# A change to a kernel

A Trainium2 kernel in raw Bass. Each change is traced through the code before it is run; then its result is given, and at the end why.

## The inputs

From the reference program:

~~~python
kernel_name = 'mk_vit_tower_d2_tok_img768_r4_58d432'
~~~

The reference program's inputs, by name, type and shape:

~~~text
x: float32 [64, 3, 224, 224]
L0_tok_W: float32 [192, 768]
L0_tok_b: float32 [192]
L0_attn_ln_w: float32 [192]
L0_attn_w_comp: float32 [192, 128]
L0_attn_w_qkv: float32 [128, 576]
L0_attn_w_reso: float32 [128, 48]
L0_attn_qn_w: float32 [16]
L0_attn_kn_w: float32 [16]
L0_attn_w_outgate: float32 [128, 192]
L0_attn_head_decay: float32 [12]
L0_attn_temperature: float32 [1]
L0_attn_w_proj: float32 [192, 192]
L0_attn_memn_w: float32 [192]
L0_attn_ffn_ln_w: float32 [192]
L0_attn_w1: float32 [192, 512]
L0_attn_w2: float32 [192, 512]
L0_attn_w3: float32 [512, 192]
L0_ffn_ln1_g: float32 [192]
L0_ffn_ln1_b: float32 [192]
L0_ffn_W1: float32 [768, 192]
L0_ffn_b1: float32 [768]
L0_ffn_ln2_g: float32 [768]
L0_ffn_ln2_b: float32 [768]
L0_ffn_W2: float32 [192, 768]
L0_ffn_b2: float32 [192]
L0_ffn_sparsity: float32 []
L1_attn_Wq: float32 [192, 192]
L1_attn_bq: float32 [192]
L1_attn_Wk: float32 [192, 192]
L1_attn_bk: float32 [192]
L1_attn_Wv: float32 [192, 192]
L1_attn_bv: float32 [192]
L1_attn_Wout: float32 [192, 192]
L1_attn_bout: float32 [192]
L1_ffn_w1: float32 [768, 192]
L1_ffn_b1: float32 [768]
L1_ffn_alpha_w1: float32 [768]
L1_ffn_alpha_a1: float32 [192]
L1_ffn_w2: float32 [192, 768]
L1_ffn_b2: float32 [192]
L1_ffn_alpha_w2: float32 [192]
L1_ffn_alpha_a2: float32 [768]
~~~

## The kernel

This version passes the check below. Parts that the changes do not touch are left out, as marked.

~~~python
from contextlib import ExitStack
import numpy as np
import concourse.bass as bass
from concourse import mybir
F32 = mybir.dt.float32
BF16 = mybir.dt.bfloat16
I32 = mybir.dt.int32
ALU = mybir.AluOpType
ACT = mybir.ActivationFunctionType
X = mybir.AxisListType.X
IMAGES, CHANNELS, SIDE, GRID = 64, 3, 224, 14
PATCH = SIDE // GRID
TOKENS = GRID * GRID
D = 192
KT = 2
KP = D // KT
# ... lines 17 to 21 left out
GH = 512
GJ = GH // 128
# ... lines 24 to 31 left out
GROUP, GROUP_C, GROUP_P = 448, 4, 112
GROUPS = IMAGES * TOKENS // GROUP
FC = 128
FLAT = 2 * FC
# ... lines 36 to 60 left out
    end = items - (items - first) % 2
# ... lines 62 to 73 left out
    end = items - (items - first) % 2
# ... lines 75 to 109 left out
        bank = [psum(f"bank{i}") for i in range(8)]
# ... lines 111 to 130 left out
        def sb(name, shape, dt=F32):
            return ctx.enter_context(nc.sbuf_tensor(name, shape, dt))
        self.absw = sb("abs_w", [128, 2, N_W // 128])
        self.below = sb("below", [128, 2, N_W // 128], BF16)
        self.found = sb("found_bits", [128, 2], I32)
        self.trial = sb("trial_bits", [128, 2], I32)
        self.bit = sb("bit", [128, 2], I32)
        self.keep = sb("keep", [128, 2], I32)
        self.counts = sb("counts", [128, 2])
        self.rank = sb("rank", [128, 4])
        self.ones = sb("ones", [128, 128])
        self.counted = sem("quantile_counted")
        self.summed = sem("quantile_summed")
        self.kept = sem("quantile_bit_kept")
def phase_a(nc, t, dst, bank, sem, stored, quant):
    with ExitStack() as ctx:
        def sb(name, shape, dt=F32):
            return ctx.enter_context(nc.sbuf_tensor("a_" + name, shape, dt))
        def s(name):
            return sem("a_" + name)
        C, N2 = 2, FLAT
        ident = sb("ident", [128, 128])
        w_tok = sb("w_tok", [128, PIX_T, D])
        b_tok = sb("b_tok", [FC, D])
# ... lines 155 to 163 stand in the diff
        line = sb("line", [FC, 2 * TOKENS])
        line_i = sb("line_i", [FC, 2 * TOKENS], I32)
        at_query = sb("at_query", [FC, 2, C, FC])
        lane_i = sb("lane_i", [FC, 2], I32)
        lane = sb("lane", [FC, 2])
        marks = sb("marks", [FC, 2, 3, C])
        mask = sb("mask", [FC, 2, C, FC])
        kv = sb("kv", [128, C, HG, 4 * (DH + 1)])
        qk_w = sb("qk_w", [CH, 2, DH])
        causal = sb("causal", [FC, FC])
        diag = sb("diag", [128, 4, DH + 1])
        position = sb("position", [CH, C])
        decay = sb("decay", [CH, 3, H])
        df = sb("df", [CH, C, H])
        half_temp = sb("half_temp", [FC, 1])
        minus_one = sb("minus_one", [FC, 1])
        power = sb("power", [128, 2 * H])
        eps = sb("eps", [128, 4, 2 * H])
        pixels = sb("pixels", [128, 2, PIX_T, N2])
        h = sb("h", [FC, 2, C, D])
        stats = sb("stats", [FC, C, 6])
# ... lines 185 to 190 left out
        xn_t = sb("xn_t", [KP, KT, N2])
        lat_tanh = sb("lat_tanh", [LAT, N2])
        lat = sb("lat", [LAT, N2])
# ... lines 194 to 201 left out
        qk_e = sb("qk_e", [FC, C, 2 * H, DH])
        qk_f = sb("qk_f", [FC, 2, C, 2 * H, 2 * DH])
        reso = sb("reso", [FC, C, H, 4])
        gate_tanh = sb("gate_tanh", [FC, C, D])
        out_gate = sb("out_gate", [FC, 2, C, D])
        v_raw = sb("v_raw", [FC, C, H, DH])
        gate = sb("gate", [FC, 10, C * H])
        v_f = sb("v_f", [FC, 2, C, H, 2 * DH])
        qk_t = sb("qk_t", [128, 2, C, 2, HG, FC])
        scores = sb("scores", [FC, C, H, FC])
        state = sb("state", [128, 2, C, H, 2 * DH])
        sums_t = sb("sums_t", [128, C, HG * FC])
        den = sb("den", [FC, 2, C * H])
        o = sb("o", [FC, C, D])
        junk = sb("junk", [FC, 4, D])
        o_ms = sb("o_ms", [FC, C])
        o_r = sb("o_r", [FC, C])
        o_t = sb("o_t", [KP, KT, N2])
        attn = sb("attn", [FC, C, D])
        x1 = sb("x1", [FC, C, D])
        h_x0 = sb("h_x0", [FC, 2, C, D])
        h_x1 = sb("h_x1", [FC, 2, C, D])
# ... lines 224 to 230 stand in the diff
        h_new = sb("h_new", [FC, 2, C, D])
        def two_chunks(b):
            return b[:, 0:2 * D].rearrange("p (c d) -> p c d", c=C)
        tok_p, wp_p, down_p = two_chunks(bank[0]), two_chunks(bank[0]), two_chunks(bank[6])
        sum_p = bank[0][:, 2 * D:2 * D + 2]
        lat_p = bank[1][:LAT, 0:N2]
# ... lines 237 to 242 stand in the diff
        constants = s("constants_loaded")
        prepped = s("constants_prepared")
        pixels_in = [s(f"pixels_loaded_{i}") for i in range(2)]
        tok_done = s("tokens_embedded")
        h_ready = s("h_ready")
        mv_ready = s("ln_stats")
        ln_scaled = s("ln_scales")
        xn_ready = s("xn_ready")
        xt_done = s("xn_transposed")
        xt_copied = s("xn_t_ready")
        lat_done = s("latent_projected")
        lat_tanhed = s("latent_tanh")
        lat_ready = s("latent_ready")
        proj_done = s("latent_outputs")
        act_read = s("latent_outputs_read_by_act")
        sq_ready = s("qk_squares")
        scaled = s("qk_scales")
        qkn_ready = s("qk_normed")
        gate_ready = s("out_gate_ready")
        qkc_ready = s("qk_cos_part")
        qks_ready = s("qk_sin_part")
# ... lines 264 to 275 left out
        pv_done = s("attention_summed")
# ... lines 277 to 289 left out
        xft_done = s("xf_transposed")
        xft_copied = s("xf_t_ready")
        gu_done = s("gate_up_done")
        gu_tanhed = s("up_tanh")
        silu_ready = s("up_silu")
        gated_ready = s("gated_ready")
        down_done = s("down_done")
        hn_ready = s("h_new_ready")
        amp_ready = s("gate_amplitude")
        base_tanhed = s("base_gate_tanh")
        steps_p = Steps(s("steps_on_gpsimd"))
        steps_v = Steps(s("steps_on_vector"))
        prep_d = s("decay_on_vector")
        prep_p = s("prepare_on_gpsimd")
        prep_v = s("prepare_on_vector")
        prep_a = s("prepare_on_scalar")
        row_ready = s("position_rows_ready")
        row_stored = s("position_rows_stored")
        rows_loaded = [s(f"position_rows_loaded_{i}") for i in range(2)]
        marked = s("image_bounds_marked")
        mask_ready = s("mask_ready")
        inner_ready = s("features_of_the_carried_image")
        state_ready = s("states_ready")
        row_table = nc.dram_tensor("a_position_rows", (2, TOKENS, ROW), F32, kind="Internal").ap()
        window = row_table.rearrange("r l x -> (r l) x")
# ... lines 315 to 324 stand in the diff
            (diag[:], t["diag"]), (position[:], t["position"]),
            (decay[:, 0, :], t["head_decay"].partition_broadcast(CH)),
            (half_temp[:], t["temperature"].partition_broadcast(FC)),
            (quant.absw[:, 0, :], t["q_w1"]), (quant.absw[:, 1, :], t["q_w2"]),
            (quant.rank[:, 0:1], t["sparsity"].partition_broadcast(128)),
        ]
        block = ctx.enter_context(nc.Block())
        @block.sync
        def _(sp):
            with nc.allow_non_contiguous_dma(reason="small vectors by row"):
                for to, of in loads:
                    sp.dma_start(to, of).then_inc(constants, 16)
            flat_out = dst.rearrange("i n d -> (i n) d").rearrange("(t c p) d -> t p c d", p=FC, c=C)
            def body(s0, s1, s2, s3, s4):
                if s0:
                    n, p = s0
                    reuse(sp, tok_done, n)
                    to = 0
                    for image, at, count in image_runs((n - 1) * FLAT, FLAT, 3):
                        sp.dma_start(pixels[:, p, :, to:to + count], t["pixels"][image][:, :, at:at + count])\
                            .then_inc(pixels_in[p], 16)
# ... lines 346 to 350 left out
                        sp.wait_ge(prep_p, 13)
                        for r in range(2):
                            sp.dma_start(row_table[r].rearrange("(c p) x -> p c x", c=C), row[:]).then_inc(row_stored, 16)
                        sp.wait_ge(row_stored, 32)
                    reuse(sp, o_ready, n)
                    reuse(sp, vf_ready, n)
                    for c in range(C):
                        at = ((n - 1) * FLAT + c * FC) % TOKENS
                        sp.dma_start(rows_in[:, p, c, :], window[at:at + FC]).then_inc(rows_loaded[p], 16)
                        sp.dma_start(at_query[:, p, c, :], line[:, at:at + FC]).then_inc(rows_loaded[p], 16)
                if s4:
                    n, p = s4
                    sp.wait_ge(hn_ready, n)
                    sp.dma_start(flat_out[n - 1], h_new[:, p]).then_inc(stored[p], 16)
            unrolled(FLATS, 5, body)
            for p in range(2):
                sp.wait_ge(stored[p], 16 * of_parity(FLATS, p))
        @block.tensor
        def _(pe):
            def transpose4(to, of):
                for c in range(C):
# ... lines 372 to 386 stand in the diff
                        if c and g == 0:
                            pe.wait_ge(st_masked, (n - 1) * 8 + j + 1)
                        r = slice(32 * j, 32 * j + DH)
                        last = pe.matmul(bank[4 + j][:, g * FC:(g + 1) * FC],
                                         qk_t[r, p, c, 1, g, :], qk_t[r, p, c, 0, g, :], start=True, stop=True)
                        if g == HG - 1:
                            last.then_inc(st_done, 1)
            def project(c):
                pe.matmul(qkr_p[c][:, 0:432], lat[:, c * FC:(c + 1) * FC], w_lat[:, 0:432], start=True, stop=True)
                pe.matmul(vg_p[c][:, 0:384], lat[:, c * FC:(c + 1) * FC], w_lat[:, 432:816],
                          start=True, stop=True).then_inc(proj_done, 1)
            def attend(n, p, c):
                for g in range(HG):
                    for j in range(4):
                        pe.matmul(sums_p[c][32 * j:32 * j + 32, g * FC:(g + 1) * FC], v_f[:, p, c, 4 * g + j, :],
                                  scores[:, c, j * HG + g, :], start=(g == 0), stop=False, skip_group_check=True)
                for g in range(HG):
                    last = pe.matmul(sums_p[c][:, g * FC:(g + 1) * FC],
                                     state[:, p, c, 4 * g:4 * g + 4, :].rearrange("p a b -> p (a b)"),
                                     qk_t[:, p, c, 0, g, :], start=False, stop=True, skip_group_check=True)
                last.then_inc(sums_done, 1)
            def by_token(n, c):
                pe.wait_ge(sums_copied, (n - 1) * 2 + c + 1)
                for g in range(HG):
                    last = pe.transpose(sums_p[c][:, g * FC:(g + 1) * FC], sums_t[:, c, g * FC:(g + 1) * FC], ident[:])
                return last
            def body(s0, s1, s2, s3, early):
# ... lines 414 to 427 left out
                if s3:
                    pe.wait_ge(xft_copied, s3[0])
# ... lines 430 to 442 left out
                if s2:
                    n, p = s2
                    pe.wait_ge(vf_ready, n)
                    for c in range(C):
                        for g in range(HG):
                            last = pe.matmul(kv_p[:, c, g, :],
                                             qk_f[:, p, c, H + 4 * g:H + 4 * g + 4, :].rearrange("p a b -> p (a b)"),
                                             v_f[:, p, c, 4 * g:4 * g + 4, 0:DH + 1],
                                             start=True, stop=True)
                    last.then_inc(kv_done, 1)
                    all_scores(n, p, 1)
                    reuse(pe, state_ready, n, 1)
                    if s0:
                        pe.wait_ge(h_ready, s0[0])
                    attend(n, p, 0)
                if s1:
                    if s2:
                        pe.wait_ge(st_masked, (s2[0] - 1) * 8 + 6)
                    project(1)
                if s3:
                    n, p = s3
# ... lines 464 to 470 stand in the diff
                    pe.wait_ge(kv_masked, n)
# ... lines 472 to 495 stand in the diff
                    if s0:
                        pe.wait_ge(h_ready, s0[0])
                    for c in range(C):
                        for k in range(KT):
                            last = pe.matmul(wp_p[:, c, :], o_t[:, k, c * FC:(c + 1) * FC], w_proj[:, k, :],
                                             start=(k == 0), stop=(k == KT - 1))
                    last.then_inc(wp_done, 1)
                if s0:
                    n, p = s0
                    pe.wait_ge(xn_ready, n * 2)
                    transpose4(xt_p, xn).then_inc(xt_done, 1)
                if s1:
                    n, p = s1
                    pe.wait_ge(act_read, n * 2)
                    pe.wait_ge(gate_ready, n * 2)
                    for c in range(C):
                        pe.wait_ge(inner_ready, (n - 1) * 2 + c + 1)
                        for part, to in enumerate((qt_p[c], kt_p[c])):
                            for g in range(HG):
                                last = pe.transpose(to[:, g * FC:(g + 1) * FC],
                                                    qk_f[:, p, c, part * H + 4 * g:part * H + 4 * g + 4, :]
                                                    .rearrange("p a b -> p (a b)"), ident[:])
                            last.then_inc(qkt_done, 1)
                if s3 and early:
                    pe.wait_ge(quant.counted, s3[0])
                    if s2:
                        pe.wait_ge(attn_ready, s2[0])
                    pe.matmul(sum_p, quant.ones[:], quant.counts[:], start=True, stop=True).then_inc(quant.summed, 1)
                if s3:
                    n, p = s3
                    pe.wait_ge(gated_ready, n * GJ)
                    for c in range(C):
                        for j in range(GJ):
                            last = pe.matmul(down_p[:, c, :], gated[:, j, c * FC:(c + 1) * FC], w_down[:, j, :],
                                             start=(j == 0), stop=(j == GJ - 1))
                    last.then_inc(down_done, 1)
                if s2:
                    n, p = s2
# ... lines 534 to 540 stand in the diff
        def _(act):
            act.wait_ge(constants, 16 * len(loads))
            nc.scalar.activation(decay[:, 1, :], decay[:, 0, :], ACT.Exp, scale=-1.0).then_inc(prep_a, 1)
            act.wait_ge(prep_v, 1)
            nc.scalar.activation(decay[:, 0, :], decay[:, 1, :], ACT.Ln).then_inc(prep_a, 1)
            act.wait_ge(prep_a, 2)
            for c in range(C):
                nc.scalar.activation(df[:, c, :], decay[:, 0, :], ACT.Exp, scale=position[:, c:c + 1])\
                    .then_inc(prep_a, 1)
            nc.scalar.mul(w_lat[:], w_lat[:], 0.5).then_inc(prep_a, 1)
            nc.scalar.mul(w_down[:], w_down[:], 0.5).then_inc(prep_a, 1)
            act.wait_ge(prep_a, 6)
            nc.scalar.mul(half_temp[:], half_temp[:], 0.5).then_inc(prepped, 1)
            def tanh_up(n, j):
                act.wait_ge(gu_done, (n - 1) * GJ + j + 1)
                nc.scalar.activation(up_tanh[:, j, :], gu_p[j % 2][:, 0:N2], ACT.Tanh, scale=0.5)\
                    .then_inc(gu_tanhed, 1)
            def copy_sums(n, c):
                act.wait_ge(sums_done, (n - 1) * 2 + c + 1)
                nc.scalar.copy(sums_t[:, c, :], sums_p[c]).then_inc(sums_copied, 1)
            def body(s0, s1, s2, s3):
                if s1:
                    n, p = s1
                    act.wait_ge(lat_done, n)
                    nc.scalar.activation(lat_tanh[:], lat_p, ACT.Tanh, scale=0.5).then_inc(lat_tanhed, 1)
                    reuse(act, vf_ready, n, 1)
                    for c in range(C):
                        act.wait_ge(proj_done, (n - 1) * 2 + c + 1)
                        nc.scalar.activation(qk_sq[:, c, :], qkr_p[c][:, 0:384], ACT.Square).then_inc(sq_ready, 1)
                        nc.scalar.activation(gate_tanh[:, c, :], vg_p[c][:, D:2 * D], ACT.Tanh, scale=0.5)
                        nc.scalar.activation(reso[:, c].rearrange("p h f -> p (h f)"), qkr_p[c][:, 384:432],
                                             ACT.Tanh, scale=0.5)
                        nc.scalar.copy(v_raw[:, c].rearrange("p h e -> p (h e)"), vg_p[c][:, 0:D])\
                            .then_inc(act_read, 1)
                        if s2 and c == 0:
                            copy_sums(s2[0], 0)
                if s2 and not s1:
# ... lines 578 to 587 stand in the diff
                    for c in range(C):
                        last = nc.scalar.activation(junk[:, c], o[:, c, :], ACT.Square, accum_out=o_ms[:, c:c + 1])
                    last.then_inc(o_squared, 1)
                if s2:
                    act.wait_ge(ot_done, s2[0])
                    nc.scalar.copy(o_t[:], xt_p).then_inc(ot_copied, 1)
                if s3:
                    tanh_up(s3[0], 2)
                if s1:
                    n, p = s1
                    for c in range(C):
                        act.wait_ge(rope_ready, (n - 1) * 2 + c + 1)
                        nc.scalar.activation(qk_e[:, c], qk_x[:, c], ACT.Exp, bias=minus_one[:, 0:1]).then_inc(exp_ready, 1)
                if s3:
                    tanh_up(s3[0], 3)
                if s1:
                    n, p = s1
                    act.wait_ge(marked, n)
                    for c in range(C):
                        act.wait_ge(qkf_ready, (n - 1) * 2 + c + 1)
                        for part in range(2):
                            f = qk_f[:, p, c, part * H:part * H + H, :]
                            last = nc.scalar.activation(f[:, :, DH:2 * DH], f[:, :, 0:DH], ACT.Copy,
                                                        scale=marks[:, p, part, c:c + 1])
                        last.then_inc(inner_ready, 1)
                if s2:
                    n, p = s2
                    act.wait_ge(x1_ready, n)
                    for c in range(C):
                        last = nc.scalar.activation(junk[:, 2 + c], x1[:, c, :], ACT.Square, accum_out=x_ms[:, c:c + 1])
                    last.then_inc(x1_squared, 1)
                if s0:
                    n, p = s0
                    act.wait_ge(xt_done, n)
                    nc.scalar.copy(xn_t[:], xt_p).then_inc(xt_copied, 1)
                if s2:
                    n, p = s2
                    act.wait_ge(xr_ready, n)
                    for c in range(C):
                        last = nc.scalar.activation(xf[:, c, :], x1[:, c, :], ACT.Copy, scale=x_r[:, c:c + 1])
                    last.then_inc(xf_ready, 1)
                if s1:
                    n, p = s1
                    reuse(act, pv_done, n)
                    for c in range(C):
                        for part, of in enumerate((qt_p[c], kt_p[c])):
                            act.wait_ge(qkt_done, (n - 1) * 4 + 2 * c + part + 1)
                            nc.scalar.copy(qk_t[:, p, c, part].rearrange("p g n -> p (g n)"),
                                           of[:, 0:HG * FC]).then_inc(qkt_copied, 1)
                    act.wait_ge(amp_ready, n)
                    nc.scalar.activation(gate[:, 8, :], gate[:, 7, :], ACT.Tanh, scale=half_temp[:, 0:1])\
# ... lines 639 to 645 stand in the diff
            ts, tt = nc.gpsimd.tensor_scalar, nc.gpsimd.tensor_tensor
            def body(s0, s1, s2, s3):
                link = lambda ins: steps_p.link(pool, ins)
                steps_p.begin(pool)
                if s1:
                    n, p = s1
                    for c in range(C):
                        last = ts(x0[:, p, c, :], h[:, p, c, :], mv[:, p, c, 0:1], r_ln[:, p, c:c + 1],
                                  ALU.subtract, ALU.mult)
                    link(last)
                    tt(h_x0[:, p], h[:, p], x0[:, p], ALU.add).then_inc(hx0_ready, 1)
                if s0:
                    n, p = s0
                    pool.wait_ge(mv_ready, n)
                    var, r, rr = mv[:, p, :, 1], r_ln[:, p], r_rms[:, p]
                    link(tt(r, var, eps[:FC, 0, 0:C], ALU.add))
                    link(tt(r, r, power[:FC, 0:C], ALU.pow))
                    link(tt(rr, r, r, ALU.mult))
                    link(tt(rr, rr, var, ALU.mult))
                    link(ts(rr, rr, 1.0, EPS_RMS, ALU.mult, ALU.add))
                    link(tt(rr, rr, power[:FC, 0:C], ALU.pow))
# ... lines 667 to 681 left out
                def cos_part(n, p, c):
                    pool.wait_ge(qkn_ready, (n - 1) * 2 + c + 1)
                    for part in range(2):
                        hs = slice(part * H, part * H + H)
                        last = tt(qk_c[:, c, hs, :], qk_n[:, c, hs, :],
                                  rows_in[:, p, c, part * DH:(part + 1) * DH].unsqueeze(1)
                                  .broadcast_to([FC, H, DH]), ALU.mult)
# ... lines 689 to 701 left out
                if s2:
                    n, p = s2
                    pool.wait_ge(x1_squared, n)
                    link(tt(x_r[:], x_ms[:], eps[:FC, 2, 0:C], ALU.add))
                    tt(x_r[:], x_r[:], power[:FC, 0:C], ALU.pow).then_inc(xr_ready, 1)
                    reuse(pool, hn_ready, n)
                    tt(h_x1[:, p], h_x0[:, p], attn[:], ALU.add).then_inc(hx_ready, 1)
                if s1:
# ... lines 710 to 719 left out
                    reuse(pool, pv_done, n)
                    for c in range(C):
                        tt(v_f[:, p, c, :, 0:DH], v_raw[:, c],
                                  G[9][:, c * H:(c + 1) * H].unsqueeze(2).broadcast_to([FC, H, DH]), ALU.mult)
# ... lines 724 to 729 left out
            for i, value in enumerate((EPS_LN, DH * EPS_RMS, D * EPS_RMS, 0.6)):
# ... lines 731 to 739 left out
        def _(dve):
# ... lines 741 to 758 left out
            cos = [row[:, :, part * DH:(part + 1) * DH] for part in range(2)]
            sin = [row[:, :, (2 + part) * DH:(3 + part) * DH] for part in range(2)]
            key_w, least_z = row[:, :, 4 * DH:4 * DH + H], row[:, :, 4 * DH + H:4 * DH + 2 * H]
            prep(ts(key_w, df[:], 1e-8, None, ALU.add))
            prep(nc.vector.reciprocal(key_w, key_w))
            prep(tt(key_w, key_w, decay[:, 2, :].unsqueeze(1).broadcast_to([CH, C, H]), ALU.mult))
            prep(ts(least_z, df[:], 1e-35, None, ALU.max))
            prep(nc.vector.reciprocal(least_z, least_z))
            prep(ts(least_z, least_z, 1e-5, None, ALU.mult))
            prep(ts(row[:, :, ROW - 1], position[:], -1.0, None, ALU.add))
            for part in range(2):
                def w(lo, hi):
                    return qk_w[:, part, lo:hi].unsqueeze(1).broadcast_to([CH, C, hi - lo])
                prep(tt(cos[part], rope_cs[:, :, 0, :], w(0, 16), ALU.mult))
                prep(tt(sin[part][:, :, 0:8], rope_cs[:, :, 1, 0:8], w(8, 16), ALU.mult))
                prep(tt(sin[part][:, :, 8:16], rope_cs[:, :, 1, 8:16], w(0, 8), ALU.mult))
            ts(row[:, :, 0:4 * DH], row[:, :, 0:4 * DH], 4.0, None, ALU.mult).then_inc(row_ready, 1)
            dve.wait_ge(prep_p, 13)
            prep(ts(causal[:], line[:, 0:FC], lane[:, 0:1], None, ALU.is_ge))
            for j in range(4):
                r = slice(32 * j, 32 * j + 32)
                prep(ts(diag[r].rearrange("p a b -> p (a b)"), diag[r].rearrange("p a b -> p (a b)"),
                        lane[r, 0:1], float(32 * j + DH) - 0.5, ALU.mult, ALU.is_gt))
            prep(nc.vector.memset(quant.found[:], 0))
            for k in range(KT):
# ... lines 784 to 790 stand in the diff
            prep(tt(rank[:, 2:3], rank[:, 1:2], rank[:, 0:1], ALU.is_gt))
            prep(tt(rank[:, 1:2], rank[:, 1:2], rank[:, 2:3], ALU.subtract))
            prep(tt(rank[:, 2:3], rank[:, 0:1], rank[:, 1:2], ALU.subtract))
            prep(stt(quant.absw[:], quant.absw[:], -1.0, quant.absw[:], ALU.mult, ALU.max))
            prep(nc.vector.memset(quant.bit[:], 1 << 30))
            nc.vector.memset(quant.keep[:], 0).then_inc(prepped, 1)
            def square_sums(n, c):
                dve.wait_ge(sq_ready, (n - 1) * 2 + c + 1)
                last = nc.vector.tensor_reduce(qk_ms[:, c, :], qk_sq[:, c, :].rearrange("p (n e) -> p n e", e=DH),
                                               X, ALU.add)
                return last
            def gated_ffn(n, j):
                dve.wait_ge(gu_tanhed, (n - 1) * GJ + j + 1)
                stt(up_silu[:, j, :], up_tanh[:, j, :], 1.0, gu_p[j % 2][:, 0:N2], ALU.add, ALU.mult)\
                    .then_inc(silu_ready, 1)
                dve.wait_ge(silu_ready, (n - 1) * GJ + j + 1)
                tt(gated[:, j, :], up_silu[:, j, :], gu_p[j % 2][:, N2:2 * N2], ALU.mult)\
                    .then_inc(gated_ready, 1)
            def norm_x(n, p, c):
                dve.wait_ge(ln_scaled, n)
                ts(xn[:, c, :], h[:, p, c, :], mv[:, p, c, 0:1], r_both[:, p, c:c + 1],
                   ALU.subtract, ALU.mult).then_inc(xn_ready, 1)
            def body(s0, s1, s2, s3, early):
# ... lines 814 to 822 left out
                if s0:
# ... lines 824 to 826 left out
                    tt(h[:, p], tok_p, b_tok[:].unsqueeze(1).broadcast_to([FC, C, D]), ALU.add).then_inc(h_ready, 1)
# ... lines 828 to 840 left out
                if s2:
                    n, p = s2
                    dve.wait_ge(mask_ready, n * 2)
                    for c in range(C):
                        for j in range(4):
                            dve.wait_ge(st_done, (n - 1) * 8 + c * 4 + j + 1)
                            tt(scores[:, c, j * HG:(j + 1) * HG, :],
                               bank[4 + j][:, 0:HG * FC].rearrange("p (g n) -> p g n", g=HG),
                               mask[:, p, c, :].unsqueeze(1).broadcast_to([FC, HG, FC]), ALU.mult).then_inc(st_masked, 1)
                    dve.wait_ge(kv_done, n)
                    tt(kv[:].rearrange("p c g x -> p (c g) x"), kv_p.rearrange("p c g x -> p (c g) x"),
                       diag[:].rearrange("p a b -> p (a b)").unsqueeze(1).broadcast_to([128, C * HG, 68]),
# ... lines 853 to 884 left out
                if s1:
# ... lines 886 to 895 left out
                    for c in range(C):
                        tt(qk_n[:, c], qkr_p[c][:, 0:2 * D].rearrange("p (n e) -> p n e", e=DH),
                           r[:, c * 2 * H:(c + 1) * 2 * H].unsqueeze(2).broadcast_to([FC, 2 * H, DH]),
# ... lines 899 to 901 left out
                if s1:
                    for c in range(C):
# ... lines 904 to 906 left out
                        for a, b in ((0, 8), (8, 0)):
                            sin = rows_in[:, p, c, 2 * DH:4 * DH].rearrange("p (t e) -> p t e", t=2)[:, :, a:a + 8]
                            last = tt(qs[:, :, :, a:a + 8], qn[:, :, :, b:b + 8],
                                      sin.unsqueeze(2).broadcast_to([FC, 2, H, 8]), ALU.mult)
# ... lines 911 to 913 left out
                if s2:
                    n, p = s2
                    dve.wait_ge(pv_done, n)
                    sums = [sums_p[c].rearrange("p (h e) -> p h e", e=2 * DH) for c in range(C)]
                    of = [slice(c * H, c * H + H) for c in range(C)]
# ... lines 919 to 922 left out
                    for c in range(C):
                        last = tt(o[:, c].rearrange("p (h e) -> p h e", e=DH), sums[c][:, :, 0:DH],
                                  den[:, 1, of[c]].unsqueeze(2).broadcast_to([FC, H, DH]), ALU.mult)
# ... lines 926 to 941 left out
                if s2:
# ... lines 943 to 952 left out
                    tt(x1[:], x0[:, p], attn[:], ALU.add).then_inc(x1_ready, 1)
# ... lines 954 to 967 left out
def phase_b(nc, t, src, dst, bank, sem, arrived, stored, quant):
    with ExitStack() as ctx:
        def sb(name, shape, dt=F32):
            return ctx.enter_context(nc.sbuf_tensor("b_" + name, shape, dt))
# ... lines 972 to 974 left out
        ident = sb("ident", [128, 128])
# ... lines 976 to 991 left out
        scale = sb("scale", [128, 2])
# ... lines 993 to 1044 left out
        loads = [
            (ident[:], t["ident"]), (w1[:], t["f_w1"]), (w2[:], t["f_w2"]),
# ... lines 1047 to 1075 left out
        def _(pe):
# ... lines 1077 to 1094 left out
            def body(s0, s1, s2, s3):
# ... lines 1096 to 1098 left out
                if s3:
                    n, p = s3
                    pe.wait_ge(gn_ready, n)
                    for half in range(2):
                        for j in range(3):
                            at = (half * 3 + j) * 128
                            last = pe.transpose(gt_p[half][:, j * 128:(j + 1) * 128], gn[:, p, at:at + 128], ident[:])
# ... lines 1106 to 1108 left out
                if s1:
# ... lines 1110 to 1112 left out
                    for k in range(KT):
                        last = pe.transpose(yt_p[:, k, :], y[:, p, k * KP:(k + 1) * KP], ident[:])
# ... lines 1115 to 1125 left out
        def _(act):
            def gelus(n, p, half):
                act.wait_ge(z_ready, (n - 1) * 2 + half + 1)
                hs = slice(half * HALF, (half + 1) * HALF)
                nc.scalar.activation(gelu[:, p, hs], z[:, hs], ACT.Gelu_apprx_tanh).then_inc(gelu_ready, 1)
            def body(s0, s1, s2, s3):
# ... lines 1132 to 1135 left out
                if s3:
# ... lines 1137 to 1139 left out
                    nc.scalar.copy(g_t[:, 0:3, :].rearrange("p j n -> p (j n)"), gt_p[0]).then_inc(gta_copied, 1)
                if s2:
                    gelus(*s2, 1)
                if s1:
# ... lines 1144 to 1147 left out
                    nc.scalar.copy(y_t[:, p], yt_p).then_inc(yt_copied, 1)
# ... lines 1149 to 1185 left out
        def _(dve):
# ... lines 1187 to 1205 left out
            prep(ts(scale[:], bank[0][:, 2:4], 1.0 / N_W, None, ALU.mult))
# ... lines 1207 to 1216 left out
            for w, low, m, P in ((w1, w1_low, 0, KP), (w2, w2_low, 1, 128)):
# ... lines 1218 to 1220 left out
                prep(ts(w[:], w[:], scale[:P, m:m + 1], None, ALU.mult))
# ... lines 1222 to 1227 left out
            for half in range(2):
                hs = slice(half * HALF, (half + 1) * HALF)
# ... lines 1230 to 1236 left out
            def bias(n, half):
                hs = slice(half * HALF, (half + 1) * HALF)
                dve.wait_ge(up_done, (n - 1) * 2 + half + 1)
                tt(z[:, hs], up_p[half], b1[:, hs], ALU.add).then_inc(z_ready, 1)
            def body(s0, s1, s2, s3):
# ... lines 1242 to 1251 left out
                if s2:
# ... lines 1253 to 1255 left out
                    for half in range(2):
                        hs = slice(half * HALF, (half + 1) * HALF)
# ... lines 1258 to 1279 left out
def phase_c(nc, t, src, dst, bank, sem, arrived, stored):
    with ExitStack() as ctx:
        def sb(name, shape, dt=F32):
            return ctx.enter_context(nc.sbuf_tensor("c_" + name, shape, dt))
# ... lines 1284 to 1288 left out
        ident = sb("ident", [128, 128])
# ... lines 1290 to 1348 left out
        pv_done = s("attention_summed")
# ... lines 1350 to 1356 left out
        loads = [
            (ident[:], t["ident"]), (w_q[:], t["w_q"]), (w_k[:], t["w_k"]), (w_v[:], t["w_v"]),
# ... lines 1359 to 1391 left out
        def _(pe):
# ... lines 1393 to 1408 left out
            def body(s0, s1, s2, s3, s4):
                if s2:
# ... lines 1411 to 1414 left out
                    for j in range(4):
                        rws = slice(32 * j, 32 * j + 32)
                        for g in range(HG):
                            for b in range(B):
                                cols = slice(64 * b, 64 * b + 64)
# ... lines 1420 to 1422 left out
                if s4:
# ... lines 1424 to 1427 left out
                    for k in range(KT):
                        last = pe.transpose(at_p[:, k, :], a[:, k * KP:(k + 1) * KP], ident[:])
# ... lines 1430 to 1441 left out
                if s0:
# ... lines 1443 to 1446 left out
                    for k in range(KT):
                        last = pe.transpose(yt_p[:, k, :], y[:, k * KP:(k + 1) * KP], ident[:])
                    last.then_inc(yt_done, 1)
                if s3:
# ... lines 1451 to 1454 left out
                    for half in range(2):
                        for j in range(3):
                            pair = half * 3 + j
                            last = pe.transpose(pt_p[half][:, j * 128:(j + 1) * 128],
                                                probs[:, p, 2 * pair:2 * pair + 2, :].rearrange("p a b -> p (a b)"),
                                                ident[:])
# ... lines 1461 to 1466 left out
                if s3:
# ... lines 1468 to 1472 left out
                    for b in range(B):
                        for pair in range(PAIRS):
                            last = pe.matmul(o_p[64 * b:64 * b + 64, pair * 34:(pair + 1) * 34],
                                             p_t[:, pair, 64 * b:64 * b + 64],
                                             v[:, p, b, pair].rearrange("p a b -> p (a b)"),
                                             start=(pair == 0), stop=(pair == PAIRS - 1), skip_group_check=True)
                    last.then_inc(pv_done, 1)
            pipeline(pe, TILES, 5, body)
        @block.scalar
        def _(act):
            def body(s0, s1, s2, s3, s4):
                if s4:
                    n, p = s4
                    act.wait_ge(at_done, n)
                    nc.scalar.copy(a_t[:], at_p).then_inc(at_copied, 1)
                if s1:
# ... lines 1489 to 1492 left out
                    for g in range(HG):
                        last = nc.scalar.activation(q_t[:, p, g, :], q_p[:, g * 128:(g + 1) * 128], ACT.Identity,
                                                    bias=b_qk[:, 0, g:g + 1], scale=DH ** -0.5)
# ... lines 1496 to 1502 left out
                if s0:
# ... lines 1504 to 1506 left out
                    nc.scalar.copy(y_t[:, p], yt_p).then_inc(yt_copied, 1)
                if s3:
                    n, p = s3
                    for half in range(2):
                        act.wait_ge(pt_done, (n - 1) * 2 + half + 1)
                        nc.scalar.copy(p_t[:, 3 * half:3 * half + 3, :].rearrange("p j n -> p (j n)"), pt_p[half])\
# ... lines 1513 to 1540 left out
        def _(dve):
# ... lines 1542 to 1545 left out
            def body(s0, s1, s2, s3, s4):
# ... lines 1547 to 1552 left out
                if s2:
# ... lines 1554 to 1562 left out
                    for j in range(4):
                        last = tt(diff[:, 3 * j:3 * j + 3, :],
                                  bank[4 + j][:, 0:HG * S].rearrange("p (g n) -> p g n", g=HG),
                                  top[:, 3 * j:3 * j + 3].unsqueeze(2).broadcast_to([128, HG, S]), ALU.subtract)
# ... lines 1567 to 1585 left out
                if s3:
                    n, p = s3
                    dve.wait_ge(pv_done, n)
# ... lines 1589 to 1592 left out
                    tt(a[:].rearrange("p (h e) -> p h e", e=DH), o_v[:, :, 0:DH],
                       inv[:].unsqueeze(2).broadcast_to([128, H, DH]), ALU.mult).then_inc(a_ready, 1)
                if s1:
                    n, p = s1
                    dve.wait_ge(v_done, n)
                    reuse(dve, pv_done, n)
                    for o in range(2):
                        rws = slice(64 * o, 64 * o + 64)
# ... lines 1601 to 1605 left out
def phase_d(nc, t, src, dst, bank, sem, arrived, stored):
    with ExitStack() as ctx:
        def sb(name, shape, dt=F32):
            return ctx.enter_context(nc.sbuf_tensor("d_" + name, shape, dt))
        def s(name):
            return sem("d_" + name)
        C, P = GROUP_C, GROUP_P
        ident = sb("ident", [128, 128], BF16)
# ... lines 1614 to 1644 left out
        xt_p = bank[0][:, :].bitcast(BF16)[:KP, 0:KT * GROUP].rearrange("p (k n) -> p k n", k=KT)
# ... lines 1646 to 1671 left out
        loads = [
            (ident_f[:], t["ident"]), (w1[:], t["l1_w1"]), (w2[:], t["l1_w2"]),
# ... lines 1674 to 1707 left out
        def _(pe):
            pe.wait_ge(prepped, 1)
            def body(s0, s1, s2, s3):
# ... lines 1711 to 1722 left out
                if s1:
# ... lines 1724 to 1726 left out
                    for c in range(C):
                        for k in range(KT):
                            last = pe.transpose(xt_p[:, k, c * P:(c + 1) * P], xq[:, c, k * KP:(k + 1) * KP], ident[:P, :P])
# ... lines 1730 to 1742 left out
        def _(act):
            act.wait_ge(prepped, 1)
            def body(s0, s1, s2, s3):
                if s2:
# ... lines 1747 to 1749 left out
                    for j in range(HJ):
                        act.wait_ge(up_done, (n - 1) * HJ + j + 1)
                        nc.scalar.activation(g[:, p, j, :], bank[1 + j % 4][:, 0:GROUP], ACT.Gelu,
                                             bias=cols[:, 1, j:j + 1], scale=cols[:, 0, j:j + 1]).then_inc(gelu_ready, 1)
                        if j % 3 == 2:
                            G = g[:, p, j - 2:j + 1, :]
                            act.wait_ge(gelu_ready, (n - 1) * HJ + j + 1)
                            nc.scalar.activation(G, G, ACT.Identity, bias=levels[:, 2:3], scale=means[:, 3:4])\
                                .then_inc(scaled, 1)
                if s1:
# ... lines 1760 to 1763 left out
                    nc.scalar.copy(xq_t[:, p], xt_p).then_inc(xt_copied, 1)
            pipeline(act, GROUPS, 4, body)
        @block.gpsimd
        def _(pool):
# ... lines 1768 to 1771 left out
            def body(s0, s1, s2, s3):
# ... lines 1773 to 1787 left out
                if s1:
# ... lines 1789 to 1791 left out
                    tt(h_b[:, p], h_again[:, p], b2[:P].unsqueeze(1).broadcast_to([P, C, D]), ALU.add).then_inc(hb_ready, 1)
            pipeline(pool, GROUPS, 4, body)
        @block.vector
        def _(dve):
# ... lines 1796 to 1815 left out
            prep(tt(w1[:], w1[:], inv_w1[:].unsqueeze(1).broadcast_to([KP, KT, HID]), ALU.mult))
            prep(tt(w2[:], w2[:], inv_w2[:].unsqueeze(1).broadcast_to([128, HJ, D]), ALU.mult))
# ... lines 1818 to 1822 left out
            nc.vector.tensor_copy(ident[:], ident_f[:]).then_inc(prepped, 1)
# ... lines 1824 to 1827 left out
            def body(s0, s1, s2, s3):
# ... lines 1829 to 1851 left out
                if s3:
# ... lines 1853 to 1855 left out
                    for half in range(2):
                        last = tt(o[:, 2 * half:2 * half + 2, :], down_p[half].rearrange("p (c d) -> p c d", c=2),
                                  alpha_w2[:P].unsqueeze(1).broadcast_to([P, 2, D]), ALU.mult)
# ... lines 1859 to 1865 left out
def shape_constants():
# ... lines 1867 to 1875 left out
    return {
        "ident": np.eye(128, dtype=f), "rope": np.ascontiguousarray(rope, f),
        "causal": (key <= query).astype(f), "diag": diag.astype(f),
        "position": (pos + 1).reshape(2, CH).T.astype(f).copy(),
# ... lines 1880 to 1889 left out
def kernel(**inputs):
# ... lines 1891 to 1897 left out
    arrays = {
# ... lines 1899 to 1904 left out
        "w_gu": np.stack([rows(a[at + "w1"], KP), rows(a[at + "w2"], KP)], 2),
        "w_down": rows(a[at + "w3"], 128),
        "ln_w": a[at + "ln_w"], "qn_w": a[at + "qn_w"], "kn_w": a[at + "kn_w"],
        "head_decay": a[at + "head_decay"], "temperature": a[at + "temperature"],
        "memn_w": a[at + "memn_w"], "ffn_ln_w": a[at + "ffn_ln_w"],
# ... lines 1910 to 1934 left out
~~~

## The check

Each version is built for the chip and then run in the instruction-level simulator with its race detector on. The run must end, and the outputs must be finite and agree with the reference within bounds. A version can fail by a data race, a semaphore race, a deadlock, NaN or inf, wrong values, a read of memory that it has not written, or a refusal by the build. The simulator fills memory that was never written with NaN and refuses most reads of bytes that still belong to an earlier tile.

## Change 1, to the kernel above

~~~diff
--- before.py
+++ after.py
@@ -155,9 +155,10 @@
         w_comp = sb("w_comp", [KP, KT, LAT])
         w_lat = sb("w_lat", [LAT, 3 * D + 4 * H + D])
         w_proj = sb("w_proj", [KP, KT, D])
-        w_gu = sb("w_gu", [KP, KT, 2, GH])
+        w_gu = sb("w_gu", [128, 2, 2, GH])
         w_down = sb("w_down", [128, GJ, D])
-        col = sb("col", [KP, 3, KT])
+        col = sb("col", [KP, 2, KT])
+        col_gu = sb("col_gu", [128, 2])
         rope_cs = sb("rope_cs", [CH, C, 2, DH])
         row = sb("row", [CH, C, ROW])
         rows_in = sb("rows_in", [FC, 2, C, ROW])
@@ -224,7 +225,7 @@
         x_ms = sb("x_ms", [FC, C])
         x_r = sb("x_r", [FC, C])
         xf = sb("xf", [FC, C, D])
-        xf_t = sb("xf_t", [KP, KT, N2])
+        xf_t = sb("xf_t", [128, 2, N2])
         up_tanh = sb("up_tanh", [128, GJ, N2])
         up_silu = sb("up_silu", [128, GJ, N2])
         gated = sb("gated", [128, GJ, N2])
@@ -237,6 +238,7 @@
         kv_p = bank[1][:, 0:C * HG * 4 * (DH + 1)].rearrange("p (c g x) -> p c g x", c=C, g=HG)
         sums_p = [bank[0][:, 0:HG * FC], bank[1][:, 0:HG * FC]]
         xt_p = bank[1][:KP, 0:KT * N2].rearrange("p (k n) -> p k n", k=KT)
+        xft_p = bank[1][:, 0:2 * N2].rearrange("p (k n) -> p k n", k=2)
         qkr_p, vg_p = [bank[2], bank[4]], [bank[3], bank[5]]
         qt_p, kt_p = [bank[2], bank[4]], [bank[3], bank[5]]
         gu_p = [bank[6], bank[7]]
@@ -315,10 +317,14 @@
         loads = [
             (ident[:], t["ident"]), (w_tok[:], t["w_tok"]), (b_tok[:], t["tok_b"].partition_broadcast(FC)),
             (w_comp[:], t["w_comp"]), (w_lat[:], t["w_lat"]), (w_proj[:], t["w_proj"]),
-            (w_gu[:], t["w_gu"]), (w_down[:], t["w_down"]),
+            (w_gu[0:KP, 0], t["w_gu"][:, 0]), (w_gu[KP:128, 0], t["w_gu"][0:128 - KP, 1]),
+            (w_gu[0:64, 1], t["w_gu"][128 - KP:KP, 1]), (w_gu[64:128, 1], t["w_gu"][128 - KP:KP, 1]),
+            (w_down[:], t["w_down"]),
             (col[:, 0, :], t["ln_w"].rearrange("(k p) -> p k", p=KP)),
             (col[:, 1, :], t["memn_w"].rearrange("(k p) -> p k", p=KP)),
-            (col[:, 2, :], t["ffn_ln_w"].rearrange("(k p) -> p k", p=KP)),
+            (col_gu[:, 0:1], t["ffn_ln_w"][0:128].rearrange("(p k) -> p k", k=1)),
+            (col_gu[0:64, 1:2], t["ffn_ln_w"][128:D].rearrange("(p k) -> p k", k=1)),
+            (col_gu[64:128, 1:2], t["ffn_ln_w"][128:D].rearrange("(p k) -> p k", k=1)),
             (rope_cs[:], t["rope"]),
             (qk_w[:, 0, :], t["qn_w"].partition_broadcast(CH)),
             (qk_w[:, 1, :], t["kn_w"].partition_broadcast(CH)),
@@ -372,15 +378,20 @@
                     for k in range(KT):
                         last = pe.transpose(to[:, k, c * FC:(c + 1) * FC], of[:, c, k * KP:(k + 1) * KP], ident[:])
                 return last
-            def gate_up_half(j, part):
-                for k in range(KT):
-                    last = pe.matmul(gu_p[j % 2][:, part * N2:(part + 1) * N2],
-                                     w_gu[:, k, part, j * 128:(j + 1) * 128], xf_t[:, k, :],
-                                     start=(k == 0), stop=(k == KT - 1))
-                return last
-            def gate_up(n, j):
-                gate_up_half(j, 0)
-                gate_up_half(j, 1).then_inc(gu_done, 1)
+            def gate_up_wide(pair):
+                for j in (2 * pair, 2 * pair + 1):
+                    for part in range(2):
+                        pe.matmul(gu_p[j % 2][:, part * N2:(part + 1) * N2], w_gu[:, 0, part, j * 128:(j + 1) * 128],
+                                  xf_t[:, 0, :], start=(part == 0), stop=False, skip_group_check=True)
+            def gate_up_rest(pair):
+                for part in range(2):
+                    for i, j in enumerate((2 * pair, 2 * pair + 1)):
+                        r = slice(64 * i, 64 * i + 64)
+                        last = pe.matmul(gu_p[j % 2][:, part * N2:(part + 1) * N2],
+                                         w_gu[r, 1, part, j * 128:(j + 1) * 128], xf_t[r, 1, :],
+                                         start=False, stop=True, skip_group_check=True)
+                        if part == 1:
+                            last.then_inc(gu_done, 1)
             def all_scores(n, p, c):
                 for g in range(HG):
                     for j in range(4):
@@ -464,7 +475,8 @@
                     reuse(pe, hn_ready, n, 1)
                     if s2:
                         pe.wait_ge(st_masked, s2[0] * 8)
-                    gate_up(n, 0)
+                    gate_up_wide(0)
+                    gate_up_rest(0)
                 if s2:
                     n, p = s2
                     pe.wait_ge(st_masked, n * 8)
@@ -472,24 +484,17 @@
                     pe.wait_ge(state_ready, n)
                     attend(n, p, 1)
                     by_token(n, 0)
-                if s3:
-                    gate_up(s3[0], 1)
-                if s2:
-                    by_token(s2[0], 1).then_inc(pv_done, 1)
-                if s3:
-                    n, p = s3
-                    pe.wait_ge(gated_ready, (n - 1) * GJ + 1)
-                    gate_up(n, 2)
+                    by_token(n, 1).then_inc(pv_done, 1)
                 if s3:
                     n, p = s3
                     pe.wait_ge(gated_ready, (n - 1) * GJ + 2)
-                    gate_up_half(3, 0)
+                    gate_up_wide(1)
                 if s2:
                     n, p = s2
                     pe.wait_ge(o_ready, n)
                     transpose4(xt_p, o).then_inc(ot_done, 1)
                 if s3:
-                    gate_up_half(3, 1).then_inc(gu_done, 1)
+                    gate_up_rest(1)
                 if s2:
                     n, p = s2
                     pe.wait_ge(ot_copied, n)
@@ -534,7 +539,11 @@
                     pe.wait_ge(xf_ready, n)
                     if s0:
                         pe.wait_ge(xt_copied, s0[0])
-                    transpose4(xt_p, xf).then_inc(xft_done, 1)
+                    for c in range(C):
+                        pe.transpose(xft_p[:, 0, c * FC:(c + 1) * FC], xf[:, c, 0:128], ident[:])
+                        last = pe.transpose(xft_p[:, 1, c * FC:(c + 1) * FC],
+                                            xf[:, c, 128:D].unsqueeze(1).broadcast_to([FC, 2, 64]), ident[:])
+                    last.then_inc(xft_done, 1)
             pe.wait_ge(prepped, 2)
             pipeline_in_two(pe, FLATS, 4, SEARCHED + 3, body)
         @block.scalar
@@ -578,10 +587,9 @@
                     copy_sums(s2[0], 0)
                 if s3:
                     tanh_up(s3[0], 0)
+                    tanh_up(s3[0], 1)
                 if s2:
                     copy_sums(s2[0], 1)
-                if s3:
-                    tanh_up(s3[0], 1)
                 if s2:
                     n, p = s2
                     act.wait_ge(o_ready, n)
@@ -639,7 +647,7 @@
                         .then_inc(base_tanhed, 1)
                 if s2:
                     act.wait_ge(xft_done, s2[0])
-                    nc.scalar.copy(xf_t[:], xt_p).then_inc(xft_copied, 1)
+                    nc.scalar.copy(xf_t[:], xft_p).then_inc(xft_copied, 1)
             pipeline(act, FLATS, 4, body)
         @block.gpsimd
         def _(pool):
@@ -784,7 +792,7 @@
                 prep(ts(w_comp[:, k, :], w_comp[:, k, :], col[:, 0, k:k + 1], None, ALU.mult))
                 prep(ts(w_proj[:, k, :], w_proj[:, k, :], col[:, 1, k:k + 1], 0.5 * D ** 0.5, ALU.mult, ALU.mult))
                 prep(ts(w_gu[:, k].rearrange("p a b -> p (a b)"), w_gu[:, k].rearrange("p a b -> p (a b)"),
-                        col[:, 2, k:k + 1], D ** 0.5, ALU.mult, ALU.mult))
+                        col_gu[:, k:k + 1], D ** 0.5, ALU.mult, ALU.mult))
             rank = quant.rank
             prep(ts(rank[:, 0:1], rank[:, 0:1], float(N_W - 1), None, ALU.mult))
             prep(ts(rank[:, 1:2], rank[:, 0:1], 2.0 ** 23, -2.0 ** 23, ALU.add, ALU.add))
~~~

### Trace

1. The diff in order.
 - `w_gu` goes from [96,2,2,512] to [128,2,2,512]. `col` loses its third row and `col_gu` [128,2] is new.
 - `xf_t` becomes [128,2,256]. `xft_p` is a new view of bank 1 on 128 partitions.
 - Loads: `w_gu` arrives in four pieces and the norm weight in three.
 - PE: `gate_up` and `gate_up_half` become `gate_up_wide(pair)` and `gate_up_rest(pair)` on banks 6 and 7. `gu_done` is still raised.
 - PE body: pair 0 runs before `attend(n, p, 1)`. `by_token(n,1)` moves up. Pair 1 is split around the `o` transposes. The wait for `gated_ready` at `(n-1)*GJ + 1` goes.
 - PE: `xf` is transposed into `xft_p`, its second chunk through a step-0 broadcast.
 - ACT: `tanh_up(s3[0], 1)` moves before `copy_sums(s2[0], 1)`, and the `xf_t` copy reads `xft_p`.
 - DVE: the `w_gu` scaling uses `col_gu`.

2. Do the loads fill every byte read? The host array stacks `rows(..., KP)` on axis 2, shape [96,2,2,512], and its use with `xf_t` chunk k means feature k*96+p (`rows` itself is left out). Chunk 0 takes features 0..95 on partitions 0..95, then `t["w_gu"][0:32, 1]`, features 96..127, on 96..127. Chunk 1 takes `[32:96, 1]`, features 128..191, on 0..63 and again on 64..127. `col_gu` column 0 takes features 0..127, and column 1 takes 128..191 twice. All of it is covered, and both sides agree in shape.

3. Load counts: ACT waits `16 * len(loads)`, which grows with the list. The DVE wait is left out. Its `prep` call count stays at two `w_gu` scalings, each on 128 partitions with a 128-partition scalar. No printed line reads `col[:, 2, :]` any more.

4. Space: `w_gu` is 2*2*512*4 = 8192 bytes per partition before and after, and `xf_t` is 2048 in both. `col` drops from 24 to 16 bytes and `col_gu` adds 8. There is no meaningful growth.

5. Are the partial sums right? For j=0, part 0 has `start=True`: the written bits of bank 6 are cleared and columns 0..255 overwritten. Part 1 has `start=False`: columns 256..511 have clear bits, so they are overwritten and the bits set. The Trainium skill's PSUM page states this rule: the clear covers the whole bank, and a later flagless matmul overwrites where the bit is clear. Bank 7 gets the same for j=1. The rest matmuls, all `start=False`, then find set bits and add. Each column gets features 0..127 plus 128..191 once: even j from rows 0..63, odd j from rows 64..127. That totals 192 features.

6. Could another `start=True` fall between wide and rest? Pair 0 has nothing between. Pair 1 has `transpose4(xt_p, o)`, which writes bank 1 only. Banks 6 and 7 keep their bits.

7. Row tiles: the rest matmuls start at partition 0 or 64 in both operands, which are legal starts. i=0 always writes bank 6 and i=1 always bank 7, so the two row tiles that may overlap in time never meet in one bank. The wide matmuls before them use every row group, including those of either half. The tensor engine page says matmuls complete in issue order.

8. `gu_done` order: part 1 raises it for i=0 and then i=1, giving +1, +2, and for pair 1 +3, +4. At +1, bank 6 has received its part 0 and part 1 rest; what still runs targets bank 7. So `tanh_up(n,0)` on bank 6 meets no PE write there. At +3 the same holds for j=2.

9. Bank 6/7 reuse. Before `gate_up_wide(0)`, `reuse(pe, hn_ready, n, 1)` covers `down_p`, and `st_masked` at `s2[0] * 8` covers all eight score reads. For n=1 nothing older exists. In the last trip, with no s2, the readers of flat n-1 finished before its down matmuls, through `gated_ready` at `(n-1)*GJ`. Before pair 1, `gated_ready` at `(n-1)*GJ + 2` covers DVE on both banks, and each of those followed its tanh. The removed +1 wait is implied by +2.

10. Can the new order lock up? PE issues pair 0 before it needs `kv_masked`, `state_ready` or `sums_copied`. ACT's `tanh_up(n,1)` needs `gu_done` +2, already issued by then, and after it comes `copy_sums(…,1)`, which frees `by_token(n,1)`. Then `pv_done` rises without any gated wait, as before. The suspicious point is `gu_done` +3, which used to precede the wait for `o_ready` and now follows it. Would DVE want j=2 before making `o`? DVE's j=2 needs `gu_tanhed` +3, and ACT reaches `tanh_up(s3[0], 2)` only after its waits for `o_ready` and `ot_done`, in both versions. A DVE order demanding j=2 first would have locked the earlier version too, so the later increment adds no cycle. `gate_up_rest(1)` itself waits for nothing.

11. Where DVE calls `gated_ffn(n,0)` and `(n,1)` is left out. Both inputs arrive no later in the dependency order than before: j=1 now needs neither `attend(n,p,1)` nor `copy_sums` for c=1. The wait for gated +2 stood before the `o_ready` wait already.

12. Bank 1 with partitions 96..127 now written by `xft_p`. Earlier users there are `sums_p[1]`, read by DVE for `o` and by ACT for `sums_t`. PE has waited on `o_ready` and `sums_copied`. `kv_p` was covered by `kv_masked`, and ACT's `xt_p` reads by `ot_copied` and, with an s0, `xt_copied`. On the next trip `pe.wait_ge(xft_copied, s3[0])` precedes the `kv_p` matmuls. Lines 414 to 427 before it are left out; a write there to `lat_p` would have overlapped the old `xt_p` view as well.

13. `xf_t` reuse: rest(1) of flat n-1 precedes the transposes of flat n on PE, and ACT copies only after `xft_done`. That increment is on the last transpose, so every half is written. Source and destination are both [128,2,256], one full 2 KiB bank.

14. Second transpose: the input is `xf[:, c, 128:D]` as [128,2,64] with a step of 0, output [128,128]. Output partitions q and 64+q both receive feature 128+q, which matches the doubled weights. A repeated source is a read only, and dim 0 alone steps partitions. Whether the builder's transpose accepts a three-dimensional input against a two-dimensional output is shown by no printed line; the ISA operand has room for such a pattern. This stays a residual risk.

15. Neither a missing order nor a wrong sum was found. The riskiest new accesses are the `start=False` writes to columns 256..511, closed by the part 0 `start=True` on the same bank, and the broadcast transpose, which only the builder's shape rules could refuse. The forecast is that the version passes.

Verdict before the run: it passes the check (chance of passing: 80 in 100).

### Result

The version was refused by the build.

~~~text
AssertionError: matmul: the stationary operand (lhsT) lowers to [[384, 128], [0, 2], [1, 64]], which must be a [K, M] pattern with exactly one free dimension (got 3 dims including the partition dim); slice or rearrange lhsT so its free dims merge (the compiler back end: "RHS AP can only have one free dimension")
  line 548, in _: pipeline_in_two(pe, FLATS, 4, SEARCHED + 3, body)
  line 79, in pipeline_in_two: peeled(step)
  line 76, in peeled: body(*[(step - k + 1, (step - k) % 2) if 0 <= step - k < items else None for k in range(stages)],
  line 544, in body: last = pe.transpose(xft_p[:, 1, c * FC:(c + 1) * FC],
~~~

## Trying a fix

The message names the stationary operand of `pe.transpose(xft_p[:, 1, c * FC:(c + 1) * FC],`; its print stops before the next source line, which holds the operand. There `xf[:, c, 128:D].unsqueeze(1).broadcast_to([FC, 2, 64])` gives `[384, 128]` for the partitions (row C*D = 2*192), `[0, 2]` for the repeat and `[1, 64]` for the features. A step of 0 cannot merge with a run of 64, so two free dimensions remain where one is allowed. Step 14 left this question open. The change added that line. A repair must still put features 128..191 on partitions 0..63 and 64..127 of chunk 1. Two transposes of the plain 64-column slice, one per half, do so without a wider `xf` or another ACT write. The other new stationary operands are plain slices with one free dimension.

~~~diff
--- before.py
+++ after.py
@@ -542,6 +542,6 @@
                     for c in range(C):
                         pe.transpose(xft_p[:, 0, c * FC:(c + 1) * FC], xf[:, c, 0:128], ident[:])
-                        last = pe.transpose(xft_p[:, 1, c * FC:(c + 1) * FC],
-                                            xf[:, c, 128:D].unsqueeze(1).broadcast_to([FC, 2, 64]), ident[:])
+                        for r in (slice(0, 64), slice(64, 128)):
+                            last = pe.transpose(xft_p[r, 1, c * FC:(c + 1) * FC], xf[:, c, 128:D], ident[:])
                     last.then_inc(xft_done, 1)
             pe.wait_ge(prepped, 2)
~~~

Each stationary operand is now [128, 64] with one free dimension, and its output starts at partition 0 or 64, as the matmuls into `o_p` already do. Nothing accumulates in bank 1 there, and `xft_done` is still raised once, on the last transpose. The remaining risk is a fault that the build had not reached, since the refused trip came before the first `gate_up_wide`, or a left-out wait that counts loads. Passing is likely. Chance of passing: 82 in 100.

The patched version was refused by the build.

~~~text
DOES NOT COMPILE: (Matmult: I-868)Source Kernel "kernel:"File "kernel.py",line 545 [INTERNAL_ERROR] [NCC_IBIR151] PSUM partition on transpose matrix multiplication outputs must be 0, got partition 64 instead!
[cut]
~~~

### A second try, on top of the first

The first cause held: the free-dimension assertion is gone and the program reached the back end. The first patch fell short there, and the new fault is its own. The message, cut after its third frame, names line 545, the `last = pe.transpose(xft_p[r, 1, ...` inside the added loop, and says that a transpose's PSUM output must start at partition 0 but got 64. With `r = slice(64, 128)` it starts at 64. No other printed transpose does so. The upper copy must still land on partitions 64..127, because `gate_up_rest` reads `xf_t[r, 1, :]` there for odd j. The refusal concerns transposes, while `o_p[64 * b:64 * b + 64, ...]` is already an ordinary matmul output at 64. A matmul of the slice against `ident[:]` computes the same `xf.T`, so both halves become such matmuls.

~~~diff
--- before.py
+++ after.py
@@ -543,5 +543,6 @@
                         pe.transpose(xft_p[:, 0, c * FC:(c + 1) * FC], xf[:, c, 0:128], ident[:])
                         for r in (slice(0, 64), slice(64, 128)):
-                            last = pe.transpose(xft_p[r, 1, c * FC:(c + 1) * FC], xf[:, c, 128:D], ident[:])
+                            last = pe.matmul(xft_p[r, 1, c * FC:(c + 1) * FC], xf[:, c, 128:D], ident[:],
+                                             start=True, stop=True)
                     last.then_inc(xft_done, 1)
             pe.wait_ge(prepped, 2)
~~~

The operands are [128, 64] and [128, 128], the output is [64, 128], and the shape and column position match matmuls that phase_c already builds. `start=True` clears written bits in bank 1, not data, and nothing there accumulates. Multiplying by the identity should keep values within the bounds. The count of `xft_done` is unchanged. What remains is a fault of the wide and rest matmuls that only the simulator would show. Chance of passing: 84 in 100.

The patched version passed the check.

The run confirms that both build rules are met and that the outputs stay within the bounds; it was not run on a chip. The patch cures the fault and keeps the doubled rows. It gives up transpose mode for chunk 1: two fp32 matmuls against `ident[:]` replace one transpose. "the shape and column position match matmuls that phase_c already builds" is false for shape: those outputs are 34 columns wide, not 128. The message of the second refusal is cut after its fourth frame, numbered 3, not after its third.

## Why change 1 failed

Both rules come from the build's messages. The data of `pe.transpose` is a stationary operand and needs one free dimension; a repeat would merge with its run only if its step were 64. A float32 transpose, as here, must also write PSUM from its first partition, which the ordinary float32 matmul in its place need not. Before the change, `transpose4` met both: plain slices of KP columns, written to `xt_p` on `bank[1][:KP, ...]`.

On a chip. The build refuses this version, so no program exists and nothing reaches a chip.

The trace in hindsight. Step 14 picked out the right operand but left it open: whether the builder accepts the three-dimensional input "is shown by no printed line; the ISA operand has room for such a pattern". Room in a general operand encoding was taken as a sign that the stationary operand may use it. Step 15 then named the builder's shape rules as the one thing that could refuse the version, and still forecast a pass.

Printed lines pointed the other way. The `qk_f` transposes flatten their input with `.rearrange("p a b -> p (a b)")`, and so do the `probs` transposes and the stationary `state` and `qk_f` operands of the matmuls. Those inputs merge because their bytes are contiguous; a step-0 repeat in front of a run never can. Trying that merge by hand would have exposed the difference.

Steps 5 to 8 on partial sums, bank use and `gu_done` hold on recount. The patched version keeps those lines, together with the new loads.

To carry over. When a change feeds a matmul's stationary operand or a transpose's data through a broadcast or reshaped view, write out its steps and counts and check that the free dimensions merge into one. A step-0 repeat in front of a run does not, so the duplicate must exist in memory or be made by a second instruction; if TensorE makes it from float32 data, as here, with an output that starts above PSUM partition 0, the instruction must be an ordinary float32 matmul, not a transpose.
